# A change to a kernel

A Trainium2 kernel in raw Bass. Each change is traced through the code before it is run; then its result is given, and at the end why.

## The inputs

From the reference program:

~~~python
kernel_name = 'mk_decoder_preln_d1_seqx_r4_d7d0c3'
~~~

The reference program's inputs, by name, type and shape:

~~~text
x: float32 [16, 256, 256]
ctx_1024: float32 [16, 256, 256]
L0_attn_Wq: float32 [256, 256]
L0_attn_Wk: float32 [256, 256]
L0_attn_Wv: float32 [256, 256]
L0_attn_Wo: float32 [256, 256]
L0_attn_omega: float32 [128, 64]
L0_attn_W1: float32 [256, 1024]
L0_attn_b1: float32 [1024]
L0_attn_W2: float32 [1024, 256]
L0_attn_b2: float32 [256]
L0_attn_gamma: float32 [256]
L0_attn_beta: float32 [256]
L0_xattn_edge_index: int32 [2, 16]
L0_xattn_Wq: float32 [256, 256]
L0_xattn_bq: float32 [256]
L0_xattn_Wk: float32 [256, 256]
L0_xattn_bk: float32 [256]
L0_xattn_Wv: float32 [256, 256]
L0_xattn_bv: float32 [256]
L0_ffn_Wg: float32 [16, 256]
L0_ffn_W1: float32 [16, 256, 176]
L0_ffn_W2: float32 [16, 176, 256]
L0_ffn_W3: float32 [16, 256, 176]
~~~

## The kernel

This version passes the check below. Parts that the changes do not touch are left out, as marked.

~~~python
from contextlib import ExitStack
import concourse.bass as bass
from concourse import mybir
F32 = mybir.dt.float32
F32R = mybir.dt.float32r
I32 = mybir.dt.int32
BF16 = mybir.dt.bfloat16
ALU = mybir.AluOpType
ACT = mybir.ActivationFunctionType
AX_X = mybir.AxisListType.X
P = 128
LN_EPS = 1e-5
ATTN_LN_EPS = 1e6
FEAT_EPS = 1e-6
def decoder(nc, x, ctxT, WqT, WkT, Wv, Wo, omegaT, W1, b1, W2, b2, gamma, beta,
            xWqT, xbq, xWkT, xbk, xWvT, xbv, WgT, E1, E3, E2, out):
    NSEQ, S, D = x.shape
    DC = D // P
    TS = S // P
# ... lines 20 to 22 left out
    FF = W1.shape[1]
# ... lines 24 to 35 left out
    ATW = S + P
# ... lines 37 to 60 left out
    with ExitStack() as stack:
# ... lines 62 to 77 left out
        before = sb("before", [P, P])
# ... lines 79 to 131 left out
        wv, wo = (cut(pair(n, DC * D), "p (c n) -> p c n", c=DC) for n in ("wv", "wo"))
        phi = sb1("phi", [P, 4, H, M])
        qpT = sb1("qpT", [P, H, S])
        kpT = sb1("kpT", [P, H, S])
        xnT, attnT = (cut(pair(n, DC * S), "p (c s) -> p c s", c=DC) for n in ("xnT", "attnT"))
        attn_cols = 2 * (2 * DC * H * M + 2 * DC * D) + 4 * H * M + 2 * H * S + 4 * DC * S
        up_cols = NE * 2 * INTER
        assert 2 * up_cols <= attn_cols
        w1 = cut(pair("w1", DC * FF), "p (c n) -> p c n", c=DC)
        hT = cut(pair("hT", DC * S), "p (c s) -> p c s", c=DC)
        w2 = cut(pair("w2", FC * D), "p (c n) -> p c n", c=FC)
        hidden_cols = 2 * (DC * FF + DC * S)
# ... lines 144 to 149 left out
        fT = cut(pair("fT", FC * S), "p (f s) -> p f s", f=FC)
        part_raw = sb1("part_raw", [P, UP + 2 * D])
        part_rest_hi = sb1("part_rest_hi", [P, D], F32R)
        xwv = cut(pair("xwv", DC * D), "p (c n) -> p c n", c=DC)
        y = sb1("y", [P, TS, D])[:, :, :]
        attn = y
        freed_cols += 2 * FC * S + UP + 3 * D + 2 * DC * D + TS * D
# ... lines 157 to 159 left out
        xn2T, qT, v2, prT, ctx = (cut(pair(n, DC * S), "p (c s) -> p c s", c=DC) for n in (
            "xn2T", "qT", "v2", "prT", "ctx"))
        freed_cols += 2 * DC * S
        xwq = cut(pair("xwq", DC * D), "p (c n) -> p c n", c=DC)
# ... lines 164 to 171 left out
        relu_v1 = sb1("relu_v1", [P, 4 * S + TS * H * V1W])
        relu = relu_v1[:, 0:4 * S].rearrange("p (a b s) -> p a b s", a=2, b=2)
        v1 = relu_v1[:, 4 * S:].rearrange("p (t h d) -> p t h d", t=TS, h=H)
        assert TS * TOPK * RW <= 4 * S + TS * H * V1W
# ... lines 176 to 209 left out
        ps = stack.enter_context(nc.psum_tensor("ps", [P, 8, 512], F32))
# ... lines 211 to 222 left out
        xnT_hi, attnT_hi, hT_hi, xn2T_hi, qT_hi, v2_hi, prT_hi, ctx_hi = (sem(f"{n}_hi_ready") for n in (
            "xnT", "attnT", "hT", "xn2T", "qT", "v2", "prT", "ctx"))
        cross_w_ps, cross_w_ready, shifted = (sem(n) for n in ("cross_w_ps", "cross_w_ready", "shifted"))
        ctx_ready = sem("ctx_ready")
# ... lines 227 to 232 left out
        xnT_ps, xnT_ready = sem("xnT_ps"), sem("xnT_ready")
        proj_ps, nmax_ready, phi_ready = sem("proj_ps"), sem("nmax_ready"), sem("phi_ready")
        v_ps, v1_ready = sem("v_ps"), sem("v1_ready")
# ... lines 236 to 239 left out
        attnT_ps, attnT_ready = sem("attnT_ps"), sem("attnT_ready")
        wo_ps, y_ready = sem("wo_ps"), sem("y_ready")
        zT_ps, hT_ready = sem("zT_ps"), sem("hT_ready")
        w1_ps, relu_ready, fT_ready = sem("w1_ps"), sem("relu_ready"), sem("fT_ready")
        w2_ps, xb2_ready, x1_ready = sem("w2_ps"), sem("xb2_ready"), sem("x1_ready")
        xn2T_ps, xn2T_ready = sem("xn2T_ps"), sem("xn2T_ready")
        q_ps, qT_ready = sem("q_ps"), sem("qT_ready")
        score_ps, snmax_ready, pr_ready, rsum_ready = (sem(n) for n in (
            "score_ps", "snmax_ready", "pr_ready", "rsum_ready"))
        v2_ps, v2_ready, prT_ps, prT_ready = sem("v2_ps"), sem("v2_ready"), sem("prT_ps"), sem("prT_ready")
        av_ps, xbv_ready, x2_ready = sem("av_ps"), sem("xbv_ready"), sem("x2_ready")
# ... lines 251 to 277 left out
        def hold(eng, s, value):
            eng.wait_ge(s, value)
# ... lines 280 to 324 left out
        def _(sp):
# ... lines 326 to 384 left out
            def turn(i, a, f, b, r, nxt):
# ... lines 386 to 391 left out
                if b is not None:
                    if not (isinstance(b, int) and b == NSEQ - 1):
                        sp.wait_ge(ctx_ready, b + 1)
# ... lines 395 to 451 left out
        def _(pool):
# ... lines 453 to 464 left out
            for lo in (0, S):
# ... lines 466 to 492 left out
            def split_ctx(seq):
                hold(pool, ctx_loaded, (seq + 1) * 16)
                pool.tensor_copy(ctx[0], ctx_raw).then_inc(ctx_hi, 1)
                hold(pool, ctx_hi, seq + 1)
                pool.tensor_tensor(ctx[1], ctx_raw, ctx[0].bitcast(F32), ALU.subtract).then_inc(ctx_ready, 1)
# ... lines 498 to 545 left out
            def turn(i, a, f, b, r, nxt):
# ... lines 547 to 552 left out
                if first(i):
# ... lines 554 to 559 left out
                    pool.tensor_tensor(xwv[1], raw_xv[:, :, :], xwv[0].bitcast(F32), ALU.subtract)\
# ... lines 561 to 572 left out
                if b is not None and not last_cross:
                    add_bias(b, bv_sb, xn2_ready, xbv_ready)
                    if last_ffn:
                        load_experts_up()
                    if not (isinstance(b, int) and b == NSEQ - 1):
                        hold(pool, v2_ps, b + 1)
                        pool.wait_ge(score_ps, b + 1)
                        split_ctx(b + 1)
                if r is not None and not last_turn:
                    keep_rows(r)
                if last_cross:
                    keep_rows(r + 1)
                if r is not None and not last_ffn and not buffer_of(r):
                    place_rows(r)
                if last_cross:
                    load_experts_last()
                if nxt is not None:
                    root(0, nxt, eps_ln)
                if b is not None and not last_ffn:
                    root(3, b, eps_ln)
                if r is not None and not last_ffn:
                    store_rows(r)
                if f is not None:
                    root(2, f, eps_ln)
                if last_ffn:
                    root(3, b, eps_ln)
                if a is not None:
                    root(1, a, eps_attn)
                if last_ffn:
                    load_experts_down()
                    place_rows(r)
                    store_rows(r)
            def load(dst, src, s):
                pool.dma_start(dst, src).then_inc(s, 16)
            def load_experts_up():
                pool.wait_ge(parts_kept, NE * 6 * 16 + 16)
                pool.wait_ge(wo_ps, NSEQ)
                load(e13_lo[0], up_lo_dram[:, 0], em_loaded)
                load(e13_lo[1], up_lo_dram[:, 1], em_loaded)
                load(e13_hi[:, 0], up_hi_dram[:, 0], em_loaded)
                pool.wait_ge(w1_ps, NSEQ * 4)
                load(e13_hi[:, 1], up_hi_dram[:, 1], em_loaded)
            def load_experts_down():
                pool.wait_ge(w2_ps, NSEQ)
                load(e2a[0], down_hi_dram, e2_loaded)
                load(e2b[0:LO + IR], rest_dram, e2_loaded)
            def load_experts_last():
                pool.wait_ge(score_ps, NSEQ)
                load(e2a[1], down_lo_dram, e2_loaded)
            root(0, 0, eps_ln)
            pool.wait_ge(ffn_loaded, 16 * 6)
            pool.wait_ge(cross_loaded, 16 * 7)
            in_turns(pool, turn)
            pool.wait_ge(x2_ready, NSEQ)
            pool.memset(hid, 0.0).then_inc(hid_zero, 1)
            pool.wait_ge(row_ready, 2)
            pool.wait_ge(placed, NSEQ * 16 * TOPK * TS)
            for o in range(2):
                pool.indirect_dma_start(edge[:, o, :], None, row_dram, bass.IndirectOffsetOnAxis(edge_i[:, o:o + 1], 0))\
                    .then_inc(edges_loaded, 16)
            def scatter(s, u):
                hold(pool, sidx_ready, s + 1)
                hold(pool, yg_ready, s + 1)
                hold(pool, may_add, s + 1)
                pool.indirect_dma_start(out_rows, bass.IndirectOffsetOnAxis(sidx[:, u:u + 1], 0), yg[:, u, :], None,
                                        bounds_check=NT * P - 1, oob_is_err=False, compute_op=ALU.add).then_inc(scattered[u], 16)
            in_groups(lambda s, u, last: scatter(s, u), pool)
        @block.tensor
        def _(pe):
            def mm(out_, lhsT, rhs, start=True, stop=True):
                return pe.matmul(out_, lhsT, rhs, start=start, stop=stop)
            def keep_clock(bank, n):
                for _ in range(n):
                    mm(ps[:, bank, 0:S], ident[:, :], mask[:, 0:S])
            def turn_tiles(bank, src):
                for c in range(DC):
                    for t in range(TS):
                        lo = c * S + t * P
                        last = pe.transpose(ps[:, bank, lo:lo + P], src[:, t, c * P:(c + 1) * P], ident[:, :])
                return last
            def mm3(out_, lhsT, rhs, at_l, at_r, start, stop):
                mm(out_, lhsT[0][at_l], rhs[0][at_r], start, False)
                mm(out_, lhsT[0][at_l], rhs[1][at_r], False, False)
# ... lines 656 to 672 stand in the diff
                    for h in range(H):
                        lo = n * H * D + h * D + c * P
                        last = mm(ps[:, 2 * n + c, h * M:(h + 1) * M], raw_wT[:, lo:lo + P], raw_wT[:, 2 * H * D:])
                    last.then_inc(fused_ps, 1)
            def beta_w1(lo, hi):
                for ff in range(lo, hi):
                    for c in range(DC):
                        last = mm(ps[:, 4, ff:ff + 1], raw_w1[:, c, ff * P:(ff + 1) * P], bet_sb[:, c:c + 1],
                                  c == 0, c == DC - 1)
                return last
            def turn_cross_weights():
                pe.wait_ge(cross_loaded, 16 * 7)
                for bank, raw in ((6, raw_xq), (7, raw_xk)):
                    for e in range(DC):
                        for c in range(DC):
                            lo = e * D + c * P
                            last = pe.transpose(ps[:, bank, lo:lo + P], raw[:, c, e * P:(e + 1) * P], ident[:, :])
                    last.then_inc(cross_w_ps, 1)
            def score_weights():
                pe.wait_ge(cross_w_ready, 3)
                for c in range(DC):
                    for e in range(DC):
                        mm(ps[:, 6, c * D:(c + 1) * D], nat_q[:, e, c * P:(c + 1) * P], nat_k[:, e, :],
                           e == 0, e == DC - 1)
                for c in range(DC):
                    for e in range(DC):
                        mm(ps[:, 7, D + c:D + c + 1], nat_k[:, e, c * P:(c + 1) * P], bq_sb[:, e:e + 1],
                           e == 0, e == DC - 1)
                for t in range(TS):
                    for e in range(DC):
                        mm(ps[:, 7, D + DC + t:D + DC + t + 1], bk_rows[:, e, :], bq_sb[:, e:e + 1],
                           e == 0, e == DC - 1)
                for e in range(DC):
                    last = mm(ps[:, 7, 0:D], bk_rows[:, e, :], nat_q[:, e, :], e == 0, e == DC - 1)
                last.then_inc(cross_w_ps, 1)
            def turn_next(a):
                pe.wait_ge(xn_ready, a + 1)
                turn_tiles(5, xn_next).then_inc(xnT_ps, 1)
            def turn_router_rows(b, bank):
                pe.wait_ge(xn3_ready, b + 1)
                turn_tiles(bank, xn3).then_inc(xn3T_ps, 1)
            def router(b, bank):
                pe.wait_ge(xn3T_ready, b + 1)
                for t in range(TS):
                    for c in range(DC):
                        last = mm(ps[:, bank, t * NE:(t + 1) * NE], xn3T[:, c, t * P:(t + 1) * P], wg_sb[:, c, :],
                                  c == 0, c == DC - 1)
                last.then_inc(logit_ps, 1)
            def turn(i, a, f, b, r, nxt):
                last_ffn = isinstance(i, int) and i == NSEQ
                last_cross = isinstance(i, int) and i == NSEQ + 1
                def project(g, w):
                    t = g % TS
                    for c in range(DC):
                        last = mm3(ps[:, g, :], xnT, w, cols(c, t * P, P), cols(c, 0, H * M), c == 0, c == DC - 1)
                    last.then_inc(proj_ps, 1)
                def ffn_in(g, bank):
                    for n in range(2):
                        for c in range(DC):
                            last = mm3(ps[:, bank, n * S:(n + 1) * S], w1, hT, cols(c, (2 * g + n) * P, P),
                                       cols(c, 0, S), c == 0, c == DC - 1)
                    last.then_inc(w1_ps, 1)
# ... lines 735 to 747 stand in the diff
                    elif not first(b):
                        pe.wait_ge(logit_ready, b)
                    if last_ffn:
                        keep_clock(0, 8)
                    pe.wait_ge(xn2_ready, b + 1)
                    turn_tiles(6, xn2).then_inc(xn2T_ps, 1)
                if a is not None:
                    project(1, wq)
                if last_ffn:
                    keep_clock(0, 2)
                if f is not None:
                    pe.wait_ge(z_ready, f + 1)
                    turn_tiles(4, y).then_inc(zT_ps, 1)
# ... lines 761 to 768 stand in the diff
                    if first(f):
                        pe.wait_ge(split_lo, N_DVE_SPLIT)
                        pe.wait_ge(pool_split_lo, N_POOL_SPLIT)
                    pe.wait_ge(hT_ready, f + 1)
                    ffn_in(0, 2)
                    ffn_in(1, 3)
                if b is not None:
                    if not last_ffn:
# ... lines 777 to 788 stand in the diff
                    pe.wait_ge(oh_ready, r + 1)
                    oh_rows = oh[:, :, :].rearrange("p t e -> p (t e)")
                    mm(ps[:, 5, 0:TS * NE], before_01[:, :], oh_rows)
                    mm(ps[:, 5, TS * NE:2 * TS * NE], ones_01[:, :], oh_rows).then_inc(rank_ps, 1)
                if f is not None:
                    if a is not None:
                        pe.wait_ge(phi_ready, a * 4 + 2)
                    ffn_in(2, 0)
                if f is not None:
                    ffn_in(3, 1)
                if a is not None:
                    if f is not None:
                        pe.wait_ge(relu_ready, f * 4 + 2)
                    if first(a):
                        pe.wait_ge(split_lo, N_ATTN_SPLIT)
                    project(2, wk)
                    project(3, wk)
                if isinstance(i, int) and i == NSEQ + 2:
                    keep_clock(2, 6)
# ... lines 808 to 814 stand in the diff
                                   ff == 0, ff == FC - 1)
                    return last
                if f is not None:
                    pe.wait_ge(fT_ready, f * 4 + 2)
                    ffn_out(0, 0, FC // 2)
                if last_cross:
                    keep_clock(2, 5)
                if b is not None:
                    pe.wait_ge(pr_ready, b + 1)
                    turn_tiles(7, pr).then_inc(prT_ps, 1)
                if f is not None:
                    pe.wait_ge(fT_ready, f * 4 + 4)
                    ffn_out(0, FC // 2, FC)
                if last_ffn:
                    ffn_out(1, 0, FC).then_inc(w2_ps, 1)
                    count_choices()
                def turn_phi(g0, done):
                    pe.wait_ge(phi_ready, a * 4 + (g0 + 2))
                    for h in range(H):
                        for t in range(TS):
                            last = pe.transpose(ps[:, g0 + h // 2, h % 2 * S + t * P:h % 2 * S + (t + 1) * P],
                                                phi[:, g0 + t, h, :], ident[:, :])
                        if h % 2:
                            last.then_inc(done, 1)
                if a is not None:
                    turn_phi(0, qpT_ps)
                    turn_phi(2, kpT_ps)
                if f is not None and not last_ffn:
                    ffn_out(1, 0, 2)
# ... lines 844 to 852 stand in the diff
                    pe.wait_ge(qpT_ready, a + 1)
                    pe.wait_ge(kpT_ready, a + 1)
                    for h in range(H):
                        mm(ps[:, h, 0:S], kpT[:, h, 0:P], qpT[:, h, :])
                        mm(ps[:, h, S:ATW], kpT[:, h, P:S], qpT[:, h, P:S]).then_inc(aT_ps, 1)
                if f is not None and not last_ffn:
                    ffn_out(1, 2, FC // 2)
                if a is not None:
                    pe.wait_ge(v1_ready, a + 1)
                    for h in range(H):
                        pe.wait_ge(aT_ready, a * 4 + (h + 1 if h > 1 else 2))
                        col = slice(h * V1W, (h + 1) * V1W)
                        mm(ps[:, 0, col], aT[:, h, 0:P], v1[:, 0, h, :])
                        mm(ps[:, 1, col], aT[:, h, P:S], v1[:, 0, h, :], True, False)
                        last = mm(ps[:, 1, col], aT[:, h, S:ATW], v1[:, 1, h, :], False, True)
                    last.then_inc(num_ps, 1)
                if first(i):
                    pe.wait_ge(ffn_loaded, 16 * 6)
                    beta_w1(0, 4)
                if f is not None and not last_ffn:
                    ffn_out(1, FC // 2, FC - 2)
                if last_cross:
                    keep_clock(2, 7)
                if b is not None and not last_ffn:
                    turn_router_rows(b, 7)
                if last_cross:
                    keep_clock(2, 1)
                if first(i):
                    turn_cross_weights()
                    beta_w1(4, FC).then_inc(b1_ps, 1)
                if nxt is not None:
                    if r is not None:
                        pe.wait_ge(counts_ready, r + 1)
                    turn_next(nxt)
                if a is not None:
                    pe.wait_ge(attn_ready, a + 1)
                    turn_tiles(2, attn).then_inc(attnT_ps, 1)
                if f is not None and not last_ffn:
                    ffn_out(1, FC - 2, FC).then_inc(w2_ps, 1)
# ... lines 892 to 899 stand in the diff
            pe.wait_ge(const_ready, N_CONST)
            fuse(0)
            turn_next(0)
            fuse(1)
            in_turns(pe, turn)
            keep_clock(2, 9)
            pe.wait_ge(row_ready, 1)
            mm(ps[0:1, 1, 0:P], expert_of_tile[:, :], ident[:, :])
            mm(ps[0:1, 1, P:2 * P], row_g[:, :], ident[:, :]).then_inc(expert_ps, 1)
            pe.wait_ge(em_loaded, 16 * 4)
            pe.wait_ge(plan_ready, 1)
            expert_at = {}
            def expert_of(s, u, keep):
                e = expert_at.pop(u, None)
                if e is None:
                    e = nc.values_load_multi_w_load_instructions(
                        expert_i[0:1, bass.ds(s, 1)], engines=[mybir.EngineType.PE], min_val=0, max_val=NE - 1,
                        skip_runtime_bounds_check_because="VectorE limits the expert numbers to 0..NE-1")[1][0]
                if keep:
                    expert_at[u] = e
                return e
            def turn_rows(s, u):
                pe.wait_ge(rows_loaded[u], (s - u) * PER + 16)
                for c in range(DC):
                    last = pe.transpose(ps[:, u % 2, c * P:(c + 1) * P], xg[:, u, c * P:(c + 1) * P], ident[:, :])
                last.then_inc(xgT_ps, 1)
            def up(s, u):
                e = expert_of(s, u, True)
                def part(x_part, w, c, start, stop):
                    return mm(ps[:, 2 + u % 2, 0:2 * INTER], xgT[x_part][:, u % 2, c, :],
                              w[:, bass.ds(e, 1), :].rearrange("p e i -> p (e i)"), start, stop)
                pe.wait_ge(xgT_hi, s + 1)
                for c in range(DC):
                    part(0, e13_hi[:, c], c, c == 0, False)
                    part(0, e13_lo[c], c, False, False)
                pe.wait_ge(xgT_ready, s + 1)
                for c in range(DC):
                    last = part(1, e13_hi[:, c], c, False, c == DC - 1)
                last.then_inc(e13_ps, 1)
            def turn_hidden(s, u):
                pe.wait_ge(hid_ready, s + 1)
                for c in range(2):
                    last = pe.transpose(ps[:, 4 + u % 2, c * P:(c + 1) * P], hid[:, u % 2, c * P:(c + 1) * P],
                                        ident[:, :])
                last.then_inc(hidT_ps, 1)
            def down(s, u):
                e = expert_of(s, u, False)
                if not (isinstance(s, int) and s < 2):
                    pe.wait_ge(yg_ready, s - 1)
                pe.wait_ge(hidT_hi, s + 1)
                def part(hid_part, c, w, rows, start, stop):
                    return mm(ps[:, 6 + u % 2, 0:D], hidT[hid_part][0:rows, u % 2, c, :],
                              w[0:rows, bass.ds(e, 1), :].rearrange("p e d -> p (e d)"), start, stop)
                part(0, 0, e2a[0], P, True, False)
                part(0, 0, e2a[1], P, False, False)
                part(0, 1, e2b, LO + IR, False, False)
                pe.wait_ge(hidT_ready, s + 1)
                part(1, 0, e2a[0], P, False, False)
                part(1, 1, e2b, LO + IR, False, True).then_inc(e2_ps, 1)
            keep_clock(2, 10)
            turn_rows(0, 0)
            turn_rows(1, 1)
            up(0, 0)
            def slot_tiles(s, u, last):
                if isinstance(s, int) and s == 1:
                    pe.wait_ge(edges_loaded, 16 * 2)
                    for o in range(2):
                        last_mm = mm(ps[0:1, 1, (2 + o) * P:(3 + o) * P], edge[:, o, D:D + 1], ident[:, :])
                    last_mm.then_inc(edge_ps, 1)
                if isinstance(s, int) and s == 3:
                    pe.wait_ge(edges_read, 1)
                if not (last and u + 2 >= LEFT):
                    turn_rows(s + 2, (u + 2) % GB)
                if not (last and u + 1 >= LEFT):
                    up(s + 1, (u + 1) % GB)
                if isinstance(s, int) and s == 1:
                    pe.wait_ge(e2_loaded, 16 * 3)
                if not first(s):
                    down(s - 1, (u - 1) % GB)
                turn_hidden(s, u)
# ... lines 980 to 982 left out
        def _(act):
# ... lines 984 to 987 left out
            def copy_next(a):
                act.wait_ge(xnT_ps, a + 1)
                copy(xnT[0], bank(5)).then_inc(xnT_hi, 1)
# ... lines 991 to 996 left out
            for w, raw in ((wv, raw_v), (wo, raw_o)):
# ... lines 998 to 1002 left out
            for c in range(DC):
                act.activation(w1[0][:, c, :], raw_w1[:, c, :], ACT.Copy, scale=gam_sb[:, c:c + 1])\
# ... lines 1005 to 1011 left out
            def turn(i, a, f, b, r, nxt):
# ... lines 1013 to 1015 left out
                if a is not None:
                    act.wait_ge(v_ps, a + 1)
# ... lines 1018 to 1047 left out
                def values(seq, bank_no):
                    act.wait_ge(v2_ps, seq + 1)
                    copy(v2[0], bank(bank_no)).then_inc(v2_hi, 1)
                if b is not None:
                    act.wait_ge(xn2T_ps, b + 1)
                    copy(xn2T[0], bank(6)).then_inc(xn2T_hi, 1)
# ... lines 1054 to 1058 left out
                if f is not None:
                    act.wait_ge(zT_ps, f + 1)
                    copy(hT[0], bank(4)).then_inc(hT_hi, 1)
                if a is not None:
                    features(0)
                if b is not None:
                    act.wait_ge(q_ps, b + 1)
                    for c in range(DC):
                        last = act.activation(qT[0][:, c, :], bank(6)[:, c, :], ACT.Identity, bias=bg_sb[:, c:c + 1])
                    last.then_inc(qT_hi, 1)
# ... lines 1069 to 1072 left out
                if first(i):
                    act.wait_ge(cross_loaded, 16 * 7)
                    copy(xwv[0], raw_xv[:, :, :]).then_inc(split_hi, 1)
# ... lines 1076 to 1115 left out
                if b is not None:
                    act.wait_ge(prT_ps, b + 1)
                    copy(prT[0], bank(7)).then_inc(prT_hi, 1)
# ... lines 1119 to 1132 left out
                if a is not None:
                    act.wait_ge(attnT_ps, a + 1)
                    copy(attnT[0], bank(2)).then_inc(attnT_hi, 1)
                if nxt is not None:
                    copy_next(nxt)
                if first(i):
# ... lines 1139 to 1142 left out
                    act.mul(xwq[0], bank(6), SCORE_SCALE).then_inc(split_hi, 1)
# ... lines 1144 to 1152 left out
            def tile_of(s):
                return nc.values_load_multi_w_load_instructions(
                    tile_i[0:1, bass.ds(s, 1)], engines=[mybir.EngineType.Activation], min_val=0, max_val=ROW_TILES - 1,
                    skip_runtime_bounds_check_because="VectorE limits the tile numbers to 0..ROW_TILES-1")[1][0]
# ... lines 1157 to 1198 left out
        def _(dve):
# ... lines 1200 to 1218 left out
            def rest(dst, whole, hi, waits, value, done):
                dve.wait_ge(waits, value)
                dve.tensor_tensor(dst, whole, hi.bitcast(F32), ALU.subtract).then_inc(done, 1)
            def rest_biased(dst, whole, bias, hi, waits, value, done):
                dve.wait_ge(waits, value)
# ... lines 1224 to 1231 left out
            def rest_next(a):
                rest(xnT[1], bank(5), xnT[0], xnT_hi, a + 1, xnT_ready)
# ... lines 1234 to 1238 left out
            for n, (w, raw) in enumerate(((wv, raw_v), (wo, raw_o))):
# ... lines 1240 to 1243 left out
            for c in range(DC):
                dve.wait_ge(split_hi, N_ATTN_SPLIT + (c + 1))
                dve.scalar_tensor_tensor(w1[1][:, c, :], raw_w1[:, c, :], gam_sb[:, c:c + 1],
                                         w1[0][:, c, :].bitcast(F32), ALU.mult, ALU.subtract).then_inc(split_lo, 1)
# ... lines 1248 to 1309 left out
            def turn(i, a, f, b, r, nxt):
# ... lines 1311 to 1323 left out
                if b is not None:
                    rest(xn2T[1], bank(6), xn2T[0], xn2T_hi, b + 1, xn2T_ready)
                if b is not None:
                    if not last_ffn:
                        rest(v2[1], bank(7), v2[0], v2_hi, b + 1, v2_ready)
                if f is not None:
                    rest(hT[1], bank(4), hT[0], hT_hi, f + 1, hT_ready)
# ... lines 1331 to 1340 left out
                if b is not None:
                    rest_biased(qT[1], bank(6), bg_sb, qT[0], qT_hi, b + 1, qT_ready)
# ... lines 1343 to 1351 left out
                if b is not None:
# ... lines 1353 to 1360 left out
                    dve.wait_ge(score_ps, b + 1)
# ... lines 1362 to 1374 left out
                if last_cross:
                    rest(prT[1], bank(7), prT[0], prT_hi, b + 1, prT_ready)
# ... lines 1377 to 1383 left out
                if last_ffn:
                    rest(v2[1], bank(6), v2[0], v2_hi, b + 1, v2_ready)
# ... lines 1386 to 1401 left out
                if b is not None:
                    if not last_cross:
                        rest(prT[1], bank(7), prT[0], prT_hi, b + 1, prT_ready)
# ... lines 1405 to 1420 left out
                if b is not None:
                    dve.wait_ge(av_ps, b + 1)
# ... lines 1423 to 1449 left out
                if a is not None:
# ... lines 1451 to 1459 left out
                    rest(attnT[1], bank(2), attnT[0], attnT_hi, a + 1, attnT_ready)
# ... lines 1461 to 1466 left out
                if a is not None:
                    dve.wait_ge(wo_ps, a + 1)
# ... lines 1469 to 1474 left out
                if first(i):
# ... lines 1476 to 1481 left out
                    dve.scalar_tensor_tensor(xwq[1], bank(6), SCORE_SCALE, xwq[0].bitcast(F32),
# ... lines 1483 to 1613 left out
~~~

## The check

Each version is built for the chip and then run in the instruction-level simulator with its race detector on. The run must end, and the outputs must be finite and agree with the reference within bounds. A version can fail by a data race, a semaphore race, a deadlock, NaN or inf, wrong values, a read of memory that it has not written, or a refusal by the build. The simulator fills memory that was never written with NaN and refuses most reads of bytes that still belong to an earlier tile.

## Change 1, to the kernel above

~~~diff
--- before.py
+++ after.py
@@ -656,17 +656,29 @@
                 return mm(out_, lhsT[1][at_l], rhs[0][at_r], False, stop)
             def cols(c, lo, n):
                 return (slice(None), c, slice(lo, lo + n))
-            def by_token(bank, srcT, w):
+            def by_token(bank, srcT, w, rest_ready, n, out=D):
                 for t in range(TS):
+                    to = ps[:, bank, t * out:(t + 1) * out]
                     for c in range(DC):
-                        last = mm3(ps[:, bank, t * D:(t + 1) * D], srcT, w, cols(c, t * P, P), cols(c, 0, D),
-                                   c == 0, c == DC - 1)
+                        at_l, at_r = cols(c, t * P, P), cols(c, 0, out)
+                        mm(to, srcT[0][at_l], w[0][at_r], c == 0, False)
+                        mm(to, srcT[0][at_l], w[1][at_r], False, False)
+                    if t == 0:
+                        pe.wait_ge(rest_ready, n)
+                    for c in range(DC):
+                        last = mm(to, srcT[1][cols(c, t * P, P)], w[0][cols(c, 0, out)], False, c == DC - 1)
                 return last
-            def by_feature(bank, srcT, w):
+            def by_feature(bank, srcT, w, rest_ready, n):
                 for e in range(DC):
+                    to = ps[:, bank, e * S:(e + 1) * S]
                     for c in range(DC):
-                        last = mm3(ps[:, bank, e * S:(e + 1) * S], w, srcT, cols(c, e * P, P), cols(c, 0, S),
-                                   c == 0, c == DC - 1)
+                        at_l, at_r = cols(c, e * P, P), cols(c, 0, S)
+                        mm(to, w[0][at_l], srcT[0][at_r], c == 0, False)
+                        mm(to, w[1][at_l], srcT[0][at_r], False, False)
+                    if e == 0:
+                        pe.wait_ge(rest_ready, n)
+                    for c in range(DC):
+                        last = mm(to, w[0][cols(c, e * P, P)], srcT[1][cols(c, 0, S)], False, c == DC - 1)
                 return last
             def fuse(n):
                 for c in range(DC):
@@ -735,13 +747,13 @@
                 if a is not None:
                     if first(a):
                         pe.wait_ge(split_lo, 4)
-                    pe.wait_ge(xnT_ready, a + 1)
-                    by_token(5, xnT, wv).then_inc(v_ps, 1)
+                    pe.wait_ge(xnT_hi, a + 1)
+                    by_token(5, xnT, wv, xnT_ready, a + 1).then_inc(v_ps, 1)
                     project(0, wq)
                 if b is not None:
                     pe.wait_ge(ctx_ready, b + 1)
                     if not last_ffn:
-                        by_token(7, ctx, xwv).then_inc(v2_ps, 1)
+                        by_token(7, ctx, xwv, ctx_ready, b + 1).then_inc(v2_ps, 1)
                     if last_cross:
                         pe.wait_ge(x2_ready, b)
                         keep_clock(2, 3)
@@ -761,8 +773,8 @@
                 if last_cross:
                     turn_router_rows(b - 1, 0)
                 if b is not None:
-                    pe.wait_ge(xn2T_ready, b + 1)
-                    by_feature(6, xn2T, xwq).then_inc(q_ps, 1)
+                    pe.wait_ge(xn2T_hi, b + 1)
+                    by_feature(6, xn2T, xwq, xn2T_ready, b + 1).then_inc(q_ps, 1)
                 if last_cross:
                     router(b - 1, 1)
                 if f is not None:
@@ -777,12 +789,8 @@
                         pe.wait_ge(v2_ready, b + 1)
                     if last_cross:
                         keep_clock(2, 3)
-                    pe.wait_ge(qT_ready, b + 1)
-                    for t in range(TS):
-                        for c in range(DC):
-                            last = mm3(ps[:, 7, t * S:(t + 1) * S], qT, ctx, cols(c, t * P, P), cols(c, 0, S),
-                                       c == 0, c == DC - 1)
-                    last.then_inc(score_ps, 1)
+                    pe.wait_ge(qT_hi, b + 1)
+                    by_token(7, qT, ctx, qT_ready, b + 1, S).then_inc(score_ps, 1)
                 def count_choices():
                     if a is not None:
                         pe.wait_ge(v1_ready, a + 1)
@@ -808,7 +816,7 @@
                 if r is not None and not last_ffn and not last_cross:
                     count_choices()
                 if last_ffn:
-                    by_token(6, ctx, xwv).then_inc(v2_ps, 1)
+                    by_token(6, ctx, xwv, ctx_ready, b + 1).then_inc(v2_ps, 1)
                 def ffn_out(t, lo, hi):
                     for ff in range(lo, hi):
                         last = mm3(ps[:, 4, t * D:(t + 1) * D], fT, w2, cols(ff, t * P, P), cols(ff, 0, D),
@@ -844,9 +852,9 @@
                 if last_cross:
                     keep_clock(2, 4)
                 if b is not None:
-                    pe.wait_ge(prT_ready, b + 1)
+                    pe.wait_ge(prT_hi, b + 1)
                     pe.wait_ge(v2_ready, b + 1)
-                    by_token(6, prT, v2).then_inc(av_ps, 1)
+                    by_token(6, prT, v2, prT_ready, b + 1).then_inc(av_ps, 1)
                 if last_cross:
                     count_choices()
                 if a is not None:
@@ -892,8 +900,8 @@
                 if b is not None and not last_ffn:
                     router(b, 6)
                 if a is not None:
-                    pe.wait_ge(attnT_ready, a + 1)
-                    by_token(3, attnT, wo).then_inc(wo_ps, 1)
+                    pe.wait_ge(attnT_hi, a + 1)
+                    by_token(3, attnT, wo, attnT_ready, a + 1).then_inc(wo_ps, 1)
                 if first(i):
                     score_weights()
             pe.wait_ge(fuse_loaded, 16 * 3)
~~~

### Trace

1. The hunks in order.
- `by_token` gains `rest_ready, n, out=D`. For each t it issues the products with `srcT[0]`, then (at t=0 only) `pe.wait_ge(rest_ready, n)`, then the products with `srcT[1]`.
- `by_feature` gets the same split, with the wait at e=0.
- a: wait `xnT_hi` in place of `xnT_ready`; `by_token(5, xnT, wv, xnT_ready, a + 1)`, output in bank 5.
- ctx to bank 7: still behind `ctx_ready`, which is passed again.
- b: wait `xn2T_hi` in place of `xn2T_ready`; `by_feature(6, xn2T, xwq, xn2T_ready, b + 1)`, output in bank 6.
- scores: wait `qT_hi`; `by_token(7, qT, ctx, qT_ready, b + 1, S)`, output in bank 7.
- last_ffn: ctx to bank 6, `ctx_ready` passed again.
- prT: wait `prT_hi`, output in bank 6.
- attnT: wait `attnT_hi`, output in bank 3.

2. Accumulation inside `by_token`. One output `to` spans D or S columns. `DC` matches 2 here: each bank holds `c * S + t * P` slices, and a 512-column bank holds two 256-wide outputs. For t=0 the order is c=0 hi·hi (start True), hi·lo, c=1 hi·hi, hi·lo, the wait, then c=0 lo·hi and c=1 lo·hi (stop at c==DC-1). Start is set once per output and stop once. The t=1 group opens only after the t=0 group has ended, so its bank-wide clear of written bits hurts no open group. The same six products per output remain, only reordered. `by_feature` has the same shape, with w as the stationary operand. The arithmetic is intact.

3. Does the single wait at t=0 cover t=1? PE issues in order, and `srcT[1]` at t=1 is read after that wait. `rest` writes the whole of `dst` in one instruction and increments `done` once, so one wait covers all columns. Closed.

4. Could a wait inside a group deadlock? For the xnT, xn2T, attnT and prT waits, DVE's `rest` needs `xnT_hi`, `xn2T_hi`, `attnT_hi` or `prT_hi`, all raised by ACT after transposes that PE has already signalled. Nothing in `rest` waits for the product PE is in the middle of. No cycle is visible.

5. The high halves as operands. `copy(xnT[0], bank(5)).then_inc(xnT_hi, 1)` writes what PE reads after `xnT_hi >= a + 1`. The same holds for `copy(xn2T[0], bank(6))`, `copy(prT[0], bank(7))` and `copy(attnT[0], bank(2))`. For qT there are DC activations and `last.then_inc(qT_hi, 1)`; both come from ACT, and the increment is on the later of them. The Trainium skill's PSUM page describes ScalarE's queue as strict FIFO, and DVE already takes this same count as covering both. Operand reads are covered.

6. The removed waits did more than guard operands. What else did `xnT_ready` protect? `turn_tiles(5, xn_next)` leaves the transposed rows in bank 5. ACT reads them in `copy(xnT[0], bank(5))`; then DVE reads them in `rest(xnT[1], bank(5), xnT[0], xnT_hi, a + 1, xnT_ready)`, which is `tensor_tensor(dst, whole, hi...)` with `whole` = bank 5. The product goes to `ps[:, 5, t * out:(t + 1) * out]`, the same bank and the same bytes.

7. Run it for a=1. ACT finishes the copy and `xnT_hi` reaches 2. Two engines are released by that one increment: DVE, which starts to read bank 5, and PE, whose first matmul has start True and overwrites `ps[:, 5, 0:256]`. The wait for `xnT_ready >= 2` comes only after four matmuls of the t=0 output have been issued. Those four writes are unordered against DVE's read of bank 5.

8. Might another wait of PE order it for a=1? Just before, in turn 0, PE's tail holds `attnT_hi`, then `attnT_ready >= 1` inside the `by_token(3, ...)` call, and on the first turn `score_weights` with `cross_w_ready >= 3`. The visible `rest(attnT[1], ...)` in DVE's turn stands before the left-out lines 1461 to 1466, and where `rest_next` is called is not printed. A later DVE increment could order one trip by chance: the a=0 trip has `pe.wait_ge(split_lo, 4)`, and `cross_w_ready` precedes the second. For a middle trip, a=2, the turn before has no `first(i)` block; PE's last waits are on attention values, and ACT's own order is the attnT copy, then `copy_next(nxt)`. So `xnT_hi` follows the attnT copy, and no printed wait reaches `rest_next`.

9. The same question for bank 6. `turn_tiles(6, xn2)` fills it, ACT copies it and raises `xn2T_hi`, and DVE reads it in `rest(xn2T[1], bank(6), xn2T[0], xn2T_hi, b + 1, xn2T_ready)`. PE now passes `xn2T_hi >= b + 1` and `by_feature(6, ...)` writes `ps[:, 6, 0:S]` with start True, before its `xn2T_ready` wait. Between the transpose and this point PE has `project(1, wq)` and, with f, a wait on `z_ready` whose producer is not printed. In the last_cross turn there is `turn_router_rows(b - 1, 0)`, a wait on the earlier row's `xn3_ready`. Neither is a printed wait for this read. Bank 6 is therefore a second instance of the fault in step 7.

10. What the hardware says: the Trainium skill's PSUM page states that a TensorE write and a VectorE read of one bank and quadrant at once raise a collision, with no arbitration. Here the bytes coincide as well, so DVE may also subtract from a product instead of from the rows.

11. Remaining places. Scores read qT from bank 6 and write bank 7; DVE's `rest_biased(qT[1], bank(6), ...)` is in another bank. Bank 7's earlier values are guarded in non-last turns by the kept `v2_ready` wait. prT lies in bank 7 and the product goes to 6; `v2_ready` is kept for the last_ffn case, where v2 came from bank 6. The later `turn_router_rows(b, 7)` follows the in-call `prT_ready` wait. attnT lies in bank 2 and the product goes to 3. For ctx, the repeated `ctx_ready` wait is already met. These close.

12. Weighing. Every operand is ready when read, but in the bank 5 and bank 6 products the output bank is the source bank of the remainder that DVE still has to take. Only `xnT_ready` and `xn2T_ready` ordered that read before the overwrite, and both now come after the first writes. The race detector should meet an unordered PE write and DVE read of PSUM; wrong values would only be a consequence. The forecast is a data race.

Verdict before the run: it fails with a data race (chance of passing: 4 in 100).

### Result

The version failed with a data race.

~~~text
PsumBankConflict: PSUM bank conflict (core 0): PE WRITE(ps) and the earlier DVE READ(ps) both use PSUM bank 5, partitions 0-31, and nothing orders them: the earlier instruction is DVE instruction #11 and engine PE is only synchronized with DVE instructions through #10.
Prior Instruction I-7183 : DVE TensorTensor wait:S[xnT_hi_ready]>=1 out=[dt.float32r@xnT_lo_set:[[512, 128], [1, 512]]] in=[dt.float32@ps_set+2560:[[4096, 128], [1, 512]], dt.float32@xnT_hi_set:[[512, 128], [1, 512]]] op=AluOpType.subtract  update:S[xnT_ready]++1
Current Instruction I-2207 :  PE Matmult wait:S[xnT_hi_ready]>=1 out=[dt.float32@ps_set+2560:[[4096, 128], [1, 256]]] in=[dt.float32r@wv_hi_set:[[512, 128], [1, 256]], dt.float32r@xnT_hi_set:[[512, 128], [1, 128]]] start_tensor_calc=True stop_tensor_calc=False tile_size=(128, 128) tile_position=(0, 0) 
~~~

## Trying a fix

Steps 6 and 7 found it: DVE I-7183 reads bank 5 (`ps_set+2560`, 5 × 512), while PE I-2207 overwrites it, both released by `xnT_hi` >= 1, so a=0. Step 9's bank 6 needs the same mend: `xnT_ready` and `xn2T_ready` before the first product.

~~~diff
--- before.py
+++ after.py
@@ -748,5 +748,5 @@
                     if first(a):
                         pe.wait_ge(split_lo, 4)
-                    pe.wait_ge(xnT_hi, a + 1)
+                    pe.wait_ge(xnT_ready, a + 1)
                     by_token(5, xnT, wv, xnT_ready, a + 1).then_inc(v_ps, 1)
                     project(0, wq)
@@ -774,5 +774,5 @@
                     turn_router_rows(b - 1, 0)
                 if b is not None:
-                    pe.wait_ge(xn2T_hi, b + 1)
+                    pe.wait_ge(xn2T_ready, b + 1)
                     by_feature(6, xn2T, xwq, xn2T_ready, b + 1).then_inc(q_ps, 1)
                 if last_cross:
~~~

DVE's reads of banks 5 and 6 now end before PE's first overwrite, as in the passing kernel. Scores, prT and attnT keep their early starts, since their outputs lie in banks other than their sources. The waits repeated inside the calls are already met, and no count changes. What remains is a left-out reader of bank 3, 6 or 7 that only `attnT_ready`, `prT_ready` or `qT_ready` had ordered; the printed waits make that unlikely. Chance of passing: 88 in 100.

The patched version passed the check.

The run confirms that the two waits together let the version pass; the bank 6 line was not tested alone, and the version was not run on a chip. The patch cures the bank 5 fault by ordering the read before the overwrite. It gives up the early starts on `xnT_hi` and `xn2T_hi`, while those on `qT_hi`, `prT_hi` and `attnT_hi` stay.

## Why change 1 failed

The deciding rule is the checker's: two engines' accesses to one PSUM bank on the same 32-partition quadrant must be ordered. In the kernel before the change, `pe.wait_ge(xnT_ready, a + 1)` guarded the bank's old contents as well as the low half. The Trainium skill's PSUM page says that such a pair collides without arbitration when both fall at the same time, so on a chip the run could end with an error and wrong data (not run).

The trace in hindsight. The forecast was right; steps 6 and 7 decided it. Step 7 ran a=1, and the message shows the same pair at a=0; whether a=1 races as well is not shown, since step 8 allows that `cross_w_ready` orders that trip.

Step 8 left open whether `split_lo` 4 might order a=0. The result settles that it does not; the calls of `rest_next` are still in left-out lines.

Step 11 is false in "Scores read qT from bank 6": the matmul reads the SBUF buffer qT, and bank 6 holds the q product that ACT and DVE read. Its conclusion for the scores holds, as the patched version keeps that early start and passes.

The second fault, bank 6 in step 9, is likely: the message does not name it, and `z_ready`'s producer is not printed. The patched version does not have it, since `xn2T_ready` is waited for first.

To carry over. When a matmul's wait is moved to an earlier semaphore, here from the remainder's to the high half's, check whether another engine may still be using the PSUM bank and quadrant that the product is written to; the old wait may be all that orders that access before the write.
